# A change to a kernel

A Trainium2 kernel in raw Bass for eight cores. Each change is traced through the code before it is run; then its result is given, and at the end why.

## The inputs

From the reference program:

~~~python
kernel_name = 'mk_seq_postln_d1_jaxref_1024_2b0b7f'
~~~

The reference program's inputs, by name, type and shape, before any split over the cores:

~~~text
L0_attn_x: float32 [4, 4096, 1024]
L0_attn_W_in: float32 [1024, 3072]
L0_attn_b_in: float32 [3072]
L0_attn_k0: float32 [1, 1024, 128]
L0_attn_k1: float32 [1, 1024, 128]
L0_attn_gamma: float32 [1024]
L0_attn_beta: float32 [1024]
L0_attn_W_out: float32 [1024, 1024]
L0_attn_b_out: float32 [1024]
L0_ffn_norm1_w: float32 [1024]
L0_ffn_w1: float32 [4096, 1024]
L0_ffn_act_scale: float32 [1]
L0_ffn_act_bias: float32 [1]
L0_ffn_norm2_w: float32 [4096]
L0_ffn_w2: float32 [1024, 4096]
~~~

## The kernel

This version passes the check below. Parts that the changes do not touch are left out, as marked.

~~~python
import numpy as np
import ml_dtypes
import concourse.bass as bass
import concourse.mybir as mybir
from concourse.bass_utils import run_bass_kernel_spmd
F32 = mybir.dt.float32
BF16 = mybir.dt.bfloat16
F16 = mybir.dt.float16
F8 = mybir.dt.float8e4
OP = mybir.AluOpType
ACT = mybir.ActivationFunctionType
AX = mybir.AxisListType.X
BFnp = ml_dtypes.bfloat16
D = 1024
OPROJ = 3072
HID = 4096
KS = 128
TILE = 128
NHALO = 2
NT = 16
NALL = NHALO + NT
NWELEM = float(HID * D)
_TRIG_NAMES = ("wf1a", "wf1b", "wf2a", "wf2b", "winv1", "nwinv1", "winv2",
               "mc", "mi", "mb")
def _phase_pair(phase_int, sgn):
    P = np.mod(phase_int, 256).astype(np.int64)
    S = np.asarray(sgn, np.float64).copy()
    quarter = (P % 64 == 0)
    v0 = np.select([P == 0, P == 64, P == 128, P == 192], [0.0, 1.0, 0.0, -1.0])
    S = np.where(quarter, S * v0, S)
    P = np.where(quarter, 64, P)
    return P.astype(np.float32), S.astype(np.float32)
def _host_consts():
    N = 256
# ... lines 35 to 37 left out
    def put(name, phase, sgn):
        P, S = _phase_pair(phase, np.broadcast_to(np.asarray(sgn, np.float64),
                                                  P0.shape))
        c["P_" + name] = P
        c["SGN_" + name] = S
# ... lines 43 to 51 left out
    fr = np.arange(128)[:, None]
# ... lines 53 to 75 left out
_CONST_SPECS = (("trig_p", [128, 1280], BF16), ("trig_s", [128, 1280], BF16),
                ("ones_sq", [128, 128], F32))
_ENGS = ("tensor", "vector", "scalar", "gpsimd", "sync")
_DMA_LANES = {"DS": 12, "DQ": 12}
_SEMS = (("T", "V", "S", "Q")
         + tuple(f"DS{i}" for i in range(_DMA_LANES["DS"]))
         + tuple(f"DQ{i}" for i in range(_DMA_LANES["DQ"])))
_INC = {"tensor": "T", "vector": "V", "scalar": "S", "gpsimd": "Q"}
class Sch:
    def __init__(self):
        self.ops = {e: [] for e in _ENGS}
        self.cnt = {s: 0 for s in _SEMS}
        self.lane = {"DS": 0, "DQ": 0}
    @staticmethod
    def _flat(toks):
        out = []
        def rec(d):
            if not d:
                return
            if isinstance(d, tuple) and len(d) == 2 and isinstance(d[0], str):
                out.append(d)
                return
            for x in d:
                rec(x)
        rec(tuple(toks))
        return tuple(out)
    def op(self, eng, fn, after=(), inc=True):
        sem = _INC[eng] if inc else None
        if sem:
            self.cnt[sem] += 1
        self.ops[eng].append((fn, self._flat(after), sem, 1))
        return (sem, self.cnt[sem]) if sem else None
    def dma(self, eng, out, in_, after=(), **kw):
        q = "DQ" if eng == "gpsimd" else "DS"
        sem = f"{q}{self.lane[q]}"
        self.lane[q] = (self.lane[q] + 1) % _DMA_LANES[q]
        after = self._flat(after)
        if self.cnt[sem] > 0:
            after = after + ((sem, self.cnt[sem]),)
        self.cnt[sem] += 16
        self.ops[eng].append((lambda e: e.dma_start(out=out, in_=in_, **kw), after, sem, 16))
        return (sem, self.cnt[sem])
    def everything(self):
        return tuple((s, v) for s, v in self.cnt.items() if v > 0)
    def replay(self, eng_name, e, sems):
        waited = {}
        for fn, after, sem, by in self.ops[eng_name]:
            need = {}
            for s, v in after:
                if waited.get(s, 0) < v:
                    waited[s] = v
                    need[s] = v
# ... lines 128 to 136 left out
    def __init__(self, nc):
        self.nc = nc
        self.base = (nc.sbuf_base + 31) // 32 * 32
        self.total = nc.sbuf_top - self.base
        self.cur = 0
    def alloc(self, name, shape, dtype):
        per_part = int(np.prod(shape[1:])) * mybir.dt.size(dtype)
        off = (self.cur + 31) // 32 * 32
        self.cur = off + per_part
        assert self.cur <= self.total, \
            f"SBUF arena overflow at {name}: {self.cur} > {self.total}"
        return self.nc.alloc_sbuf_tensor_at(name, shape, dtype,
                                            offset=self.base + off)
def build_nc():
    nc = bass.Bass("TRN2", target_bir_lowering=False)
    dram = {}
    def din(name, shape, dtype=F32):
        dram[name] = nc.dram_tensor(name, shape, dtype, kind="ExternalInput").ap()
        return dram[name]
# ... lines 156 to 163 left out
    W_out = din("W_out", [D, D])
    b_out = din("b_out", [1, D])
    nw1_r = din("nw1_r", [1, D])
    w1_t = din("w1_t", [D, HID])
    as_i = din("as_i", [1, 1])
    ab_i = din("ab_i", [1, 1])
    nw2_r = din("nw2_r", [1, HID])
# ... lines 171 to 173 left out
    out_d = nc.dram_tensor("out", [NT * TILE, D], F32, kind="ExternalOutput").ap()
    sc_xp = nc.dram_tensor("sc_xp", [NT * TILE, D], BF16, kind="Internal").ap()
    ar = Arena(nc)
    A = ar.alloc
    ones_sq = A("ones_sq", [128, 128], F32)
# ... lines 179 to 181 left out
    gamma_s = A("gamma_s", [128, 8], F32)
    beta_s = A("beta_s", [128, 8], F32)
    cc = A("cc", [128, 4], F32)
    asab = A("asab", [128, 2], F32)
# ... lines 186 to 188 left out
    nw1r = A("nw1r", [128, D], BF16)
# ... lines 190 to 192 left out
    bnst = A("bnst", [128, 24], F32)
    ss2 = A("ss2", [128, 4 * NT], F32)
    am2 = A("am2", [128, 4 * NT], F32)
    stg = [A(f"stg{i}", [128, 1024], F32) for i in range(3)]
    o_wq1 = ar.cur
    wq1 = A("wq1", [128, 8 * HID], F8)
    o_wq2 = ar.cur
    wq2a = A("wq2a", [128, 16 * D], F8)
    o_free = ar.cur
    Wg = [A(f"Wg{g}", [128, 8 * D], BF16) for g in range(3)]
    Wo = A("Wo", [128, 8 * D], BF16)
    Ktab = [[A(f"K{k}{n}", [128, D], BF16) for n in "CIB"] for k in range(2)]
    beff = [A(f"beff{g}", [128, D], BF16) for g in range(3)]
    bo = A("bo", [128, D], BF16)
    xr = [A(f"xr{i}", [128, D], F32) for i in range(4)]
    xn = [A(f"xn{i}", [128, D], BF16) for i in range(2)]
    xnT = [A(f"xnT{i}", [128, D], BF16) for i in range(3)]
    v_b = [A(f"v{i}", [128, D], BF16) for i in range(2)]
    x1_b = A("x1b", [128, D], BF16)
    x2_b = A("x2b", [128, D], BF16)
    y1 = [A(f"y1_{i}", [128, D], BF16) for i in range(2)]
    y2 = A("y2", [128, D], BF16)
    y2T = A("y2T", [128, D], BF16)
    Pb = [A(f"Pb{i}", [128, D], BF16) for i in range(4)]
    xpo = A("xpo", [128, D], BF16)
    ar.cur = o_wq1
    wst = [A(f"wst{i}", [128, D], F32) for i in range(8)]
    ar.cur = o_wq2
    stg += [A(f"stg{i}", [128, 1024], F32) for i in range(3, 7)]
    ar.cur = o_free + 8 * D * 2
    tg = [A(f"tg{i}", [128, 1280], BF16) for i in range(2)]
    tg += [A(f"tg{i}", [128, 1280], F32) for i in range(2, 5)]
    ar.cur = o_free
    wq2b = A("wq2b", [128, 16 * D], F8)
    nw2r = A("nw2r", [128, HID], BF16)
    t1 = A("t1", [128, D], F32)
    sqj = A("sqj", [128, D], BF16)
    xq1 = A("xq1", [128, D], BF16)
    xq1T = [A(f"xq1T{i}", [128, D], BF16) for i in range(2)]
    r1s = [A(f"r1s{i}", [128, D], F32) for i in range(2)]
    t2f = [A(f"t2f{i}", [128, D], F32) for i in range(4)]
    q16 = [A(f"q16{i}", [128, D], F16) for i in range(2)]
    xq2o = [A(f"xq2o{i}", [128, D], BF16) for i in range(2)]
    xq2T = [A(f"xq2T{i}", [128, D], BF16) for i in range(4)]
    xp_t = [A(f"xp{i}", [128, D], BF16) for i in range(3)]
    out_t = A("outb", [128, D], F32)
    sch = Sch()
    op, dma = sch.op, sch.dma
    from contextlib import ExitStack
    ctx = ExitStack()
    ps = [ctx.enter_context(nc.psum_tensor(f"ps{i}", [128, 1024], F32)) for i in range(4)]
    sems = {s: ctx.enter_context(nc.semaphore("sem_" + s)) for s in _SEMS}
    free = {}
    F = free.get
    turn = [0, 1, 2]
    def rot():
        i = turn.pop(0)
        turn.append(i)
        return i, F(f"ps{i}")
    def half(i, h):
        return ps[i][:, h * 512:(h + 1) * 512]
    def act(out, in_, func, after=(), **kw):
        return op("scalar", lambda e: e.activation(out, in_, func, **kw), after)
    def tt(out, a, b, o, after=()):
        return op("vector", lambda e: e.tensor_tensor(out, a, b, o), after)
    def ts(out, a, s1, s2, o0, o1=None, after=()):
        if o1 is None:
            return op("vector", lambda e: e.tensor_scalar(out, a, s1, None, o0), after)
        return op("vector", lambda e: e.tensor_scalar(out, a, s1, s2, o0, o1), after)
    def stt(out, a, s, b, o0, o1, after=()):
        return op("vector", lambda e: e.scalar_tensor_tensor(out, a, s, b, o0, o1), after)
    def table(sid, after=()):
        op("scalar", lambda e: e.add_instruction(mybir.InstLoadActFuncSet(
            name=nc.get_next_instruction_name(), act_func_set_id=sid, ins=[], outs=[])),
           after, inc=False)
# ... lines 268 to 271 left out
        if sin_set is None and ACT.Sin in fs:
# ... lines 273 to 276 left out
    MAGIC = 12582912.0
# ... lines 278 to 281 left out
    def xsrc(j):
        return x_halo[j * TILE:(j + 1) * TILE, :] if j < NHALO else \
            x_own[(j - NHALO) * TILE:(j - NHALO + 1) * TILE, :]
    tok_x, tok_ln1, tok_xn, tok_xnT, tok_xadd = {}, {}, {}, {}, {}
    tok_v, tok_x1, tok_x2, tok_y1, tok_y2, tok_y2T = {}, {}, {}, {}, {}, {}
    tok_r, tok_ln2, tok_st, out_ps = {}, {}, {}, {}
    def xload(j):
        tok_x[j] = dma("sync", xr[j % 4][:], xsrc(j), (F(f"xr{j % 4}"),))
    xload(0)
    tok_bt = dma("sync", beta_s[:], beta_t)
    tok_ones = dma("sync", ones_sq[:], dram["c_ones_sq"])
    tok_gm = dma("sync", gamma_s[:], gamma_t)
    tok_tp = dma("sync", tg[0][:], dram["c_trig_p"])
    tok_bin = [dma("sync", stg[g][0:1, :], b_in[:, g * D:(g + 1) * D]) for g in range(3)]
# ... lines 296 to 299 left out
    tok_wst = [None] * 24
    def wst_load(p, after=()):
        g, c = divmod(p, 8)
        tok_wst[p] = dma("gpsimd", wst[p % 8][:],
                         W_in[c * 128:(c + 1) * 128, g * D:(g + 1) * D], after)
# ... lines 305 to 311 left out
    tok_trig = {}
    def trig_steps():
        tP, tS, tA, tB, tC = (t[:] for t in tg)
        k = ts(tA, tP, _chi, None, OP.mult, after=(tok_tp,))
        yield
        k = stt(tB, tP, _clo, tA, OP.mult, OP.add, (k,))
        yield
        k = ts(tA, tP, 128.5, None, OP.is_gt, after=(k,))
        yield
        k = stt(tC, tA, -_thi, tB, OP.mult, OP.add, (k,))
        yield
        k = stt(tB, tA, -_tlo, tC, OP.mult, OP.add, (k,))
        table(sin_set)
        k = act(tC, tB, ACT.Sin, (k,))
        table(sqrt_set)
        yield
        yield
        tok_trig["k"] = tt(trigk[:], tg[4][:, 896:1280], tg[1][:, 896:1280], OP.mult, (k, tok_ts))
        tok_trig["f"] = tt(trig[:], tg[4][:, 0:896], tg[1][:, 0:896], OP.mult)
        yield
    wf = {n: trig[:, i * 128:(i + 1) * 128] for i, n in enumerate(_TRIG_NAMES[:7])}
    km = [trigk[:, i * 128:(i + 1) * 128] for i in range(3)]
    betab = stg[5]
    tok_bb = None
    for c in range(8):
        tok_bb = ts(betab[:, c * 128:(c + 1) * 128], ones_sq[:], beta_s[:, c:c + 1], None,
                    OP.mult, after=(tok_ones, tok_bt))
    def ln_stats(pre, j, buf, sink, after):
        o = 5 * j
        nmu, var, std, rs, nmr = (ln[pre][:, o + i:o + i + 1] for i in range(5))
        a = act(sink[:], buf[:], ACT.Identity, after, scale=-1.0 / (32.0 * D), accum_out=nmu)
        b = act(sink[:], buf[:], ACT.Square, (a,), scale=1.0 / 32.0, bias=nmu, accum_out=var)
        return act(std, var, ACT.Sqrt, (b, tok_c), bias=eps5)
    def ln_tiny(pre, j, tok):
        o = 5 * j
        nmu, var, std, rs, nmr = (ln[pre][:, o + i:o + i + 1] for i in range(5))
        a = op("vector", lambda e: e.reciprocal(rs, std), (tok,))
        return ts(nmr, nmu, rs, 32.0, OP.mult, OP.mult, (a,))
    def ln_norm(pre, j, buf, dst, tok):
        o = 5 * j
        rs, nmr = ln[pre][:, o + 3:o + 4], ln[pre][:, o + 4:o + 5]
        return act(dst[:], buf[:], ACT.Identity, (tok,), scale=rs, bias=nmr)
    def ln1_stats(j):
        t = ln_stats("1", j, xr[j % 4], xn[j % 2], (tok_x[j], F(f"xn{j % 2}")))
        tok_ln1[j] = ln_tiny("1", j, t)
    def ln1_norm(j):
        tok_xn[j] = ln_norm("1", j, xr[j % 4], xn[j % 2], tok_ln1[j])
        if j < NHALO:
            free[f"xr{j % 4}"] = tok_xn[j]
        tok_xnT[j] = dma("sync", xnT[j % 3][:].rearrange("p (j r) -> p j r", j=8), xn[j % 2][:],
                         (tok_xn[j], F(f"xnT{j % 3}")), transpose=True)
        free[f"xn{j % 2}"] = tok_xnT[j]
    tok_wg = [None] * 3
    tok_beff = [None] * 3
    def third(g, pieces):
        i, fr = 3, F("ps3")
        mm = ev = None
        for c in pieces:
            p = g * 8 + c
            for h in range(2):
                mm = op("tensor", (lambda c, p, h: lambda e: e.matmul(
                    half(i, h), betab[:, c * 128:(c + 1) * 128],
                    wst[p % 8][:, h * 512:(h + 1) * 512], start=(c == 0), stop=False,
                    skip_group_check=True))(c, p, h),
                    (tok_wst[p], tok_bb, fr if c == 0 else None), inc=(h == 1))
            ev = ts(Wg[g][:, c * D:(c + 1) * D], wst[p % 8][:], gamma_s[:, c:c + 1], None,
                    OP.mult, after=(tok_wst[p], tok_gm))
            if p + 8 < 24:
                wst_load(p + 8, (mm, ev))
            if g == 0:
                next(trig_gen, None)
        if c == 7:
            for h in range(2):
                mm = op("tensor", (lambda h: lambda e: e.matmul(
                    half(i, h), ones_sq[0:1, :], stg[g][0:1, h * 512:(h + 1) * 512],
                    start=False, stop=True, skip_group_check=True))(h),
                    (tok_bin[g], tok_ones), inc=(h == 1))
            tok_wg[g] = ev
            tok_beff[g] = op("vector", lambda e: e.tensor_copy(beff[g][:], ps[i][:]), (mm,))
            free[f"ps{i}"] = tok_beff[g]
            free[f"stg{g}"] = mm
        if g == 2 and c == 7:
            free["wst"] = (mm, ev)
            free["stg5"] = mm
    tok_K = [None, None]
    def filters(k_):
        ev = None
        for n in range(3):
            i, fr = rot()
            mm = None
            for h in range(2):
                mm = op("tensor", (lambda n, h, i: lambda e: e.matmul(
                    half(i, h), km[n], stg[3 + k_][:, h * 512:(h + 1) * 512],
                    start=True, stop=True))(n, h, i), (fr, tok_trig["k"], tok_kT[k_]), inc=(h == 1))
            ev = act(Ktab[k_][n][:], ps[i][:], ACT.Identity, (mm,))
            free[f"ps{i}"] = ev
        free[f"stg{3 + k_}"] = mm
        tok_K[k_] = ev
    def project(j, g):
        i, fr = rot()
        mm = None
# ... lines 413 to 422 left out
        return i, mm
    def proj_v(j):
        i, mm = project(j, 0)
        if j == NALL - 1:
            free["Wg0"] = mm
        dst = v_b[j % 2]
        t = tt(dst[:], ps[i][:], beff[0][:], OP.add, (mm, tok_beff[0], F(f"v{j % 2}")))
        free[f"ps{i}"] = t
        if j < NHALO:
            t = ts(dst[:], dst[:], hm_s[:, j:j + 1], None, OP.mult, after=(t, tok_hm))
        tok_v[j] = t
    def proj_gate(j, g):
        i, mm = project(j, g)
        dst = (x1_b, x2_b)[g - 1]
        t = tt(dst[:], ps[i][:], beff[g][:], OP.add, (mm, tok_beff[g], F(f"x{g}")))
        free[f"ps{i}"] = t
        (tok_x1, tok_x2)[g - 1][j] = t
    def conv_fwd(k_, prev, cur, tp, tc):
        banks = []
        for a, b in (("wf1a", "wf1b"), ("wf2a", "wf2b")):
            i, fr = rot()
            mm = None
            for h in range(2):
                s = slice(h * 512, (h + 1) * 512)
                op("tensor", (lambda a, i, h, s: lambda e: e.matmul(
                    half(i, h), wf[a], prev[:, s], start=True, stop=False))(a, i, h, s),
                    (fr, tp, tok_trig["f"]), inc=False)
                mm = op("tensor", (lambda b, i, h, s: lambda e: e.matmul(
                    half(i, h), wf[b], cur[:, s], start=False, stop=True))(b, i, h, s),
                    (tc,), inc=(h == 1))
            banks.append((i, mm))
        return banks
    def conv_prod(k_, banks):
        toks = []
        for n, (re, tab) in enumerate(((0, 0), (0, 1), (1, 1), (1, 2))):
            i, mm = banks[re]
            toks.append(tt(Pb[n][:], ps[i][:], Ktab[k_][tab][:], OP.mult,
                           (mm, tok_K[k_], F(f"Pb{n}"))))
            free[f"ps{i}"] = toks[-1]
        return toks
    def conv_inv(toks):
        i, fr = rot()
        mm = None
        for n, w in enumerate(("winv1", "winv2", "nwinv1", "winv2")):
            for h in range(2):
                s = slice(h * 512, (h + 1) * 512)
                mm = op("tensor", (lambda n, w, h, s: lambda e: e.matmul(
                    half(i, h), wf[w], Pb[n][:, s], start=(n == 0), stop=(n == 3),
                    skip_group_check=True))(n, w, h, s),
                    (fr, toks[n]), inc=(n == 3 and h == 1))
        for n in range(4):
            free[f"Pb{n}"] = mm
        return i, mm
    def gate1(j, i, mm):
        tok_y1[j] = tt(y1[j % 2][:], ps[i][:], x1_b[:], OP.mult,
                       (mm, tok_x1[j], F(f"y1_{j % 2}")))
        free[f"ps{i}"] = tok_y1[j]
        free["x1"] = tok_y1[j]
    def gate2(j, i, mm):
        tok_y2[j] = tt(y2[:], ps[i][:], x2_b[:], OP.mult, (mm, tok_x2[j], F("y2")))
        free[f"ps{i}"] = tok_y2[j]
        free["x2"] = tok_y2[j]
        tok_y2T[j] = dma("sync", y2T[:].rearrange("p (j r) -> p j r", j=8), y2[:],
                         (tok_y2[j], F("y2T")), transpose=True)
        free["y2"] = tok_y2T[j]
    def project_out(j):
        i, fr = rot()
        mm = None
        for h in range(2):
            for c in range(8):
                mm = op("tensor", (lambda h, c: lambda e: e.matmul(
                    half(i, h), y2T[:, c * 128:(c + 1) * 128],
                    Wo[:, c * D + h * 512:c * D + (h + 1) * 512],
                    start=(c == 0), stop=(c == 7)))(h, c),
                    (tok_y2T[j], tok_wo, fr) if h == 0 and c == 0 else (),
                    inc=(h == 1 and c == 7))
        free["y2T"] = mm
        out_ps[j] = (i, mm)
    def residual(j):
        i, mm = out_ps[j]
        b = xr[j % 4]
        tok_r[j] = stt(b[:], b[:], 2.0, ps[i][:], OP.mult, OP.add, (mm, tok_xadd[j]))
        free[f"ps{i}"] = tok_r[j]
    def w_piece(w, n):
        if w == 0:
            c, dc = divmod(n, 8)
            return (w1_t[dc * 128:(dc + 1) * 128, c * 1024:(c + 1) * 1024],
                    wq1[:, dc * HID + c * 1024:dc * HID + (c + 1) * 1024])
        return (w2_t[n * 128:(n + 1) * 128, :],
                (wq2a, wq2b)[n // 16][:, (n % 16) * D:(n % 16 + 1) * D])
# ... lines 513 to 521 left out
        jbuf.append(min(may, key=lambda b: max([-1] + [k for k, x in enumerate(jbuf) if x == b])))
    jnext = [None] * 128
    first = []
    seen = {}
    for k_, b_ in enumerate(jbuf):
        if b_ in seen:
# ... lines 528 to 533 left out
    tok_wqd = {}
    tok_scale = [None, None]
    njob = [0]
    def job_load(k_):
        kind, w, n = jobs[k_]
        b = jbuf[k_]
        jload[k_] = dma("gpsimd", stg[b][:], w_piece(w, n)[0], (F(f"stg{b}"),))
    tok_u = {}
    def whole(k_):
        kind, w, n = jobs[k_]
        if kind == "round" and k_ not in tok_u:
            b = stg[jbuf[k_]]
            tok_u[k_] = op("gpsimd", lambda e: e.tensor_scalar(
                b[:], b[:], wq[w][:, 1:2], MAGIC, OP.mult, OP.add), (jload[k_], tok_scale[w]))
    def work(count):
        for k_ in range(njob[0], min(128, njob[0] + count)):
            kind, w, n = jobs[k_]
            b = stg[jbuf[k_]]
            whole(k_)
            if k_ + 1 < 128:
                whole(k_ + 1)
            if kind == "sum":
                t = act(b[:], b[:], ACT.Abs, (jload[k_],), accum_out=wsum[w][:, n:n + 1])
                tok_wsum[w][n] = t
            else:
                dst = w_piece(w, n)[1]
                over = free["wst"] if w == 0 else free["Wg0"] if n >= 16 else None
                t = act(dst, b[:], ACT.Sign, (tok_u[k_], tok_c, over), bias=nmagic,
                        saturate=False)
                tok_wqd[w, n] = t
            free[f"stg{jbuf[k_]}"] = t
            if jnext[k_] is not None:
                job_load(jnext[k_])
        njob[0] = min(128, njob[0] + count)
    def mean_a(w):
        free[f"tot{w}"] = op("vector", lambda e: e.reduce_sum(
            wq[w][:, 0:1], wsum[w][:], axis=AX), tuple(tok_wsum[w]))
    def mean_b(w):
        i, fr = rot()
        mm = op("tensor", lambda e: e.matmul(ps[i][:, 0:1], ones_sq[:], wq[w][:, 0:1],
                                             start=True, stop=True), (fr, free[f"tot{w}"]))
        t = ts(wq[w][:, 2:3], ps[i][:, 0:1], 1.0 / NWELEM, 1e-5, OP.mult, OP.max, (mm,))
        free[f"ps{i}"] = t
        tok_scale[w] = op("vector", lambda e: e.reciprocal(wq[w][:, 1:2], wq[w][:, 2:3]), (t,))
    def step(i, w_a=0, w_b=0, mean=None):
        c2 = NHALO <= i - 1 < NALL
        c1 = 1 <= i < NALL
        if c2:
            f2 = conv_fwd(1, y1[(i - 2) % 2], y1[(i - 1) % 2], tok_y1[i - 2], tok_y1[i - 1])
            free[f"y1_{i % 2}"] = f2[1][1]
        if NHALO <= i - 2 < NALL:
            residual(i - 2)
        if i + 1 < NALL:
            ln1_norm(i + 1)
        if NHALO <= i - 2 < NALL:
            s2 = ln_stats("2", i - 2, xr[(i - 2) % 4], xpo, (tok_r[i - 2], F("xpo")))
        if c2:
            p2 = conv_prod(1, f2)
        if c1:
            proj_gate(i, 1)
        if mean is not None:
            mean_a(mean)
        if c2:
            g2 = conv_inv(p2)
            gate2(i - 1, *g2)
        if NHALO <= i - 2 < NALL:
            tok_ln2[i - 2] = ln_tiny("2", i - 2, s2)
        work(w_a)
        if NHALO <= i - 2 < NALL:
            j = i - 2
            t = ln_norm("2", j, xr[j % 4], xpo, tok_ln2[j])
            free[f"xr{j % 4}"] = t
            if i + 2 < NALL:
                xload(i + 2)
            tok_st[j] = dma("sync", sc_xp[(j - NHALO) * TILE:(j - NHALO + 1) * TILE, :], xpo[:],
                            (t,))
            free["xpo"] = tok_st[j]
        elif 2 <= i + 2:
            xload(i + 2)
        if c1 and i >= NHALO:
            proj_gate(i, 2)
        if c1:
            f1 = conv_fwd(0, v_b[(i - 1) % 2], v_b[i % 2], tok_v[i - 1], tok_v[i])
            free[f"v{(i + 1) % 2}"] = f1[1][1]
            p1 = conv_prod(0, f1)
        if i + 1 < NALL:
            proj_v(i + 1)
        if mean is not None:
            mean_b(mean)
        work(w_b)
        if c1:
            g1 = conv_inv(p1)
            gate1(i, *g1)
        if 0 <= i + 2 < NALL:
            ln1_stats(i + 2)
        if NHALO <= i < NALL:
            j = i
            tok_xadd[j] = op("gpsimd", (lambda j: lambda e: e.tensor_tensor(
                xr[j % 4][:], xr[j % 4][:], bo[:], OP.add))(j), (tok_xn[j], tok_boh))
        if c2:
            project_out(i - 1)
    trig_gen = trig_steps()
    table(sqrt_set)
    ln1_stats(0)
    ln1_norm(0)
    ln1_stats(1)
    third(0, range(8))
    proj_v(0)
    third(1, range(0, 4))
    step(0)
    filters(0)
    third(1, range(4, 8))
    step(1)
    tok_bo = dma("gpsimd", bo[:], b_out[0, :].partition_broadcast(128))
    tok_as = dma("sync", asab[:, 0:1], as_i[0, :].partition_broadcast(128))
    tok_ab = dma("sync", asab[:, 1:2], ab_i[0, :].partition_broadcast(128))
    filters(1)
    third(2, range(8))
    turn.append(3)
    tok_boh = ts(bo[:], bo[:], 0.5, None, OP.mult, after=(tok_bo,))
    tok_wo = tuple(dma("gpsimd", Wo[:, c * D:(c + 1) * D], W_out[c * 128:(c + 1) * 128, :])
                   for c in range(8))
    for k_ in first:
        job_load(k_)
    tok_nw1 = dma("gpsimd", nw1r[:], nw1_r[0, :].partition_broadcast(128))
    done_sum = [False, False]
    for i in range(2, NALL + 2):
        mean = None
        for w, last in ((0, 31), (1, 87)):
            if njob[0] > last and not done_sum[w]:
                mean, done_sum[w] = w, True
        if i <= 15:
            step(i, 3, 5, mean)
        elif i == 16:
            step(i, 0, 5, mean)
        elif i == 17:
            step(i, 3, 4, mean)
        else:
            step(i, 2, 2, mean)
    assert njob[0] == 128 and all(done_sum)
    over = sch.everything()
    tok_nw2 = dma("gpsimd", nw2r[:], nw2_r[0, :].partition_broadcast(128), over)
    wdone = [tuple(tok_wqd[w, n] for n in range(32)) for w in range(2)]
    def col(buf, n, t, i):
        return buf[:, n * t + i:n * t + i + 1]
    def round_to(dst, src, m_col, toks):
        h = n16[0] % 2
        n16[0] += 1
        a = ts(q16[h][:], src, m_col, 1536.0, OP.mult, OP.add, (toks, F(f"q16{h}")))
        free[f"q16{h}"] = b = ts(dst[0][:], q16[h][:], -1536.0, None, OP.add,
                                 after=(a, F(dst[1])))
        return a, b
    def scale_chain(t, pre, ss, amax, n, w, ss_tok, amax_tok):
        std, rs, c, ic, m, kk = (col(ch, 8, 2 * t + pre, i) for i in range(6))
        a = act(std, ss, ACT.Sqrt, (ss_tok, tok_c), scale=1.0 / n, bias=eps8)
        a = op("vector", lambda e: e.reciprocal(rs, std), (a,))
        cts = ts(c, amax, rs, 1e-5, OP.mult, OP.max, (a, amax_tok))
        a = op("vector", lambda e: e.reciprocal(ic, c), (cts,))
        tm = ts(m, ic, rs, 127.0, OP.mult, OP.mult, (a,))
        tk = ts(kk, c, wq[w][:, 2:3], 1.0 / 127.0, OP.mult, OP.mult)
        return {"m": m, "tm": tm, "k": kk, "tk": tk}
    U, Dn = {}, {}
    n16 = [0]
    def xp_load(t):
        U[t] = {"ld": dma("sync", xp_t[t % 3][:], sc_xp[t * TILE:(t + 1) * TILE, :],
                          (F(f"xp{t % 3}"), tok_st[t + NHALO], over if t < 3 else None))}
    def quant1(t):
        d = U[t]
        xp = xp_t[t % 3]
        ss, am = col(stat, 8, t, 0), col(stat, 8, t, 1)
        a = act(sqj[:], xp[:], ACT.Square, (d["ld"], F("sqj")), accum_out=ss)
        free["sqj"] = a
        b = tt(t1[:], xp[:], nw1r[:], OP.mult, (d["ld"], tok_nw1, F("t1")))
        c = op("vector", lambda e: e.reduce_max(am, t1[:], axis=AX, apply_absolute_value=True),
               (b,))
        d.update(scale_chain(t, 0, ss, am, D, 0, a, c))
        free["t1"], q = round_to((xq1, "xq1"), t1[:], d["m"], (d["tm"], b))
        d["xT"] = dma("sync", xq1T[t % 2][:].rearrange("p (j r) -> p j r", j=8), xq1[:],
                      (q, F(f"xq1T{t % 2}")), transpose=True)
        free["xq1"] = d["xT"]
    def up(t, c):
        i = c % 2
        d = U[t]
        mm = None
        for h in range(2):
            for dc in range(8):
                o = dc * HID + c * 1024 + h * 512
                mm = op("tensor", (lambda dc, h, o: lambda e: e.matmul(
                    half(i, h), xq1T[t % 2][:, dc * 128:(dc + 1) * 128], wq1[:, o:o + 512],
                    start=(dc == 0), stop=(dc == 7)))(dc, h, o),
                    (d["xT"], F(f"ps{i}"), wdone[0] if t == 0 and c == 0 else None)
                    if h == 0 and dc == 0 else (), inc=(h == 1 and dc == 7))
        if c == 3:
            free[f"xq1T{t % 2}"] = mm
        r = r1s[c % 2]
        free[f"ps{i}"] = a = act(r[:], ps[i][:], ACT.Relu, (mm, d["tk"]), scale=d["k"])
        a = act(r[:], r[:], ACT.Square, (a,))
        a = act(t2f[c][:], r[:], ACT.Identity, (a, tok_as, tok_ab, F(f"t2f{c}")),
                scale=asab[:, 0:1], bias=asab[:, 1:2])
        a = act(sqj[:], t2f[c][:], ACT.Square, (a, F("sqj")), accum_out=col(ss2, 4, t, c))
        free["sqj"] = a
        b = tt(t2f[c][:], t2f[c][:], nw2r[:, c * 1024:(c + 1) * 1024], OP.mult, (a, tok_nw2))
        m = op("vector", lambda e: e.reduce_max(col(am2, 4, t, c), t2f[c][:], axis=AX,
                                                apply_absolute_value=True), (b,))
        e_ = Dn.setdefault(t, {"ss": [], "t": [], "am": [], "xT": []})
        e_["ss"].append(a)
        e_["t"].append(b)
        e_["am"].append(m)
    def quant2(t):
        d = Dn[t]
        ss, am = col(stat, 8, t, 2), col(stat, 8, t, 3)
        a = op("vector", lambda e: e.reduce_sum(ss, ss2[:, 4 * t:4 * t + 4], axis=AX),
               tuple(d["ss"]))
        b = op("vector", lambda e: e.reduce_max(am, am2[:, 4 * t:4 * t + 4], axis=AX),
               tuple(d["am"]))
        d.update(scale_chain(t, 1, ss, am, HID, 1, a, b))
    def round2(t, c):
        d = Dn[t]
        o = xq2o[c % 2]
        free[f"t2f{c}"], q = round_to((o, f"xq2o{c % 2}"), t2f[c][:], d["m"], (d["tm"], d["t"][c]))
        x = dma("sync", xq2T[c][:].rearrange("p (j r) -> p j r", j=8), o[:],
                (q, F(f"xq2T{c}")), transpose=True)
        free[f"xq2o{c % 2}"] = x
        d["xT"].append(x)
    def down(t, c):
        i = 2 + t % 2
        d = Dn[t]
        mm = None
        for h in range(2):
            for q in range(8):
                n = c * 8 + q
                o = (n % 16) * D + h * 512
                mm = op("tensor", (lambda q, n, h, o: lambda e: e.matmul(
                    half(i, h), xq2T[c][:, q * 128:(q + 1) * 128],
                    (wq2a, wq2b)[n // 16][:, o:o + 512], start=(c == 0 and q == 0),
                    stop=(c == 3 and q == 7), skip_group_check=True))(q, n, h, o),
                    (d["xT"][c], F(f"ps{i}") if c == 0 else None, wdone[1] if t == 0 else None)
                    if h == 0 and q == 0 else (), inc=(h == 1 and q == 7))
        free[f"xq2T{c}"] = mm
        d["mm"] = mm
    def add_stats(t):
        d = Dn[t]
        i = 2 + t % 2
        a = stt(out_t[:], ps[i][:], d["k"], xp_t[t % 3][:], OP.mult, OP.add,
                (d["mm"], d["tk"], F("outb")))
        free[f"ps{i}"] = a
        free[f"xp{t % 3}"] = a
        bs = bnst[:, 12 * (t % 2):12 * (t % 2) + 12]
        for h in range(2):
            b = op("vector", (lambda h: lambda e: e.bn_stats(
                bs[:, h * 6:(h + 1) * 6], out_t[:, h * 512:(h + 1) * 512]))(h), (a,))
        d["mv"] = op("vector", lambda e: e.bn_aggr(mv3[:, 5 * t:5 * t + 2], bs), (b,))
    def norm(t):
        mu, var, std, rs, nmr = (col(mv3, 5, t, i) for i in range(5))
        a = act(std, var, ACT.Sqrt, (Dn[t]["mv"], tok_c), bias=eps5)
        a = op("vector", lambda e: e.reciprocal(rs, std), (a,))
        a = stt(nmr, mu, -1.0, rs, OP.mult, OP.mult, (a,))
        a = act(out_t[:], out_t[:], ACT.Identity, (a,), bias=nmr, scale=rs)
        free["outb"] = dma("sync", out_d[t * TILE:(t + 1) * TILE, :], out_t[:], (a,))
    for b_ in ("sqj", "t1", "q160", "q161", "xq1", "xq1T0", "xq1T1", "t2f0", "t2f1", "t2f2", "t2f3",
               "xq2o0", "xq2o1", "xq2T0", "xq2T1", "xq2T2", "xq2T3", "outb"):
        free[b_] = over
    xp_load(0)
    quant1(0)
    for s in range(NT + 2):
        t, p, o = s, s - 1, s - 2
        if 0 <= p < NT:
            quant2(p)
            for c in range(3):
                round2(p, c)
        if 0 <= o < NT:
            add_stats(o)
        if t + 1 < NT:
            xp_load(t + 1)
        if t < NT:
            up(t, 0)
            up(t, 1)
        if 0 <= o < NT:
            norm(o)
        if 0 <= p < NT:
            down(p, 0)
            round2(p, 3)
        if t + 1 < NT:
            quant1(t + 1)
        if t < NT:
            up(t, 2)
        if 0 <= p < NT:
            down(p, 1)
        if t < NT:
            up(t, 3)
        if 0 <= p < NT:
            down(p, 2)
            down(p, 3)
    final = sch.everything()
    with nc.Block() as block:
        @block.sync
        def _(e):
            sch.replay("sync", e, sems)
            for s, v in final:
                e.wait_ge(sems[s], v)
        @block.tensor
        def _(e):
            sch.replay("tensor", e, sems)
        @block.vector
        def _(e):
            sch.replay("vector", e, sems)
        @block.scalar
        def _(e):
            sch.replay("scalar", e, sems)
        @block.gpsimd
        def _(e):
            sch.replay("gpsimd", e, sems)
    ctx.close()
    return nc
def kernel(L0_attn_x, L0_attn_W_in, L0_attn_b_in, L0_attn_k0, L0_attn_k1,
# ... lines 849 to 852 left out
    B, T, _ = x.shape
# ... lines 854 to 879 left out
    for core in range(8):
# ... lines 881 to 893 left out
    for core in range(8):
# ... lines 895 to 899 left out
~~~

## The check

Each version is built for the chip and then run in the instruction-level simulator with its race detector on. The run must end, and the outputs must be finite and agree with the reference within bounds. A version can fail by a data race, a semaphore race, a deadlock, NaN or inf, wrong values, a read of memory that it has not written, or a refusal by the build. The simulator fills memory that was never written with NaN and refuses most reads of bytes that still belong to an earlier tile.

## Change 1, to the kernel above

~~~diff
--- before.py
+++ after.py
@@ -202,6 +202,7 @@
     Wg = [A(f"Wg{g}", [128, 8 * D], BF16) for g in range(3)]
     Wo = A("Wo", [128, 8 * D], BF16)
     Ktab = [[A(f"K{k}{n}", [128, D], BF16) for n in "CIB"] for k in range(2)]
+    o_beff = ar.cur
     beff = [A(f"beff{g}", [128, D], BF16) for g in range(3)]
     bo = A("bo", [128, D], BF16)
     xr = [A(f"xr{i}", [128, D], F32) for i in range(4)]
@@ -224,17 +225,26 @@
     tg += [A(f"tg{i}", [128, 1280], F32) for i in range(2, 5)]
     ar.cur = o_free
     wq2b = A("wq2b", [128, 16 * D], F8)
-    nw2r = A("nw2r", [128, HID], BF16)
     t1 = A("t1", [128, D], F32)
     sqj = A("sqj", [128, D], BF16)
     xq1 = A("xq1", [128, D], BF16)
-    xq1T = [A(f"xq1T{i}", [128, D], BF16) for i in range(2)]
+    xq1T = [A("xq1T0", [128, D], BF16)]
+    q16 = [A("q160", [128, D], F16)]
+    xp_t = [A(f"xp{i}", [128, D], BF16) for i in range(2)]
+    assert ar.cur == o_free + 16 * D * 2
+    nw2r = A("nw2r", [128, HID], BF16)
+    xp_t.append(A("xp2", [128, D], BF16))
+    xq1T.append(A("xq1T1", [128, D], BF16))
+    q16.append(A("q161", [128, D], F16))
+    xq2o = [A("xq2o0", [128, D], BF16)]
+    assert ar.cur == o_free + 24 * D * 2
+    ar.cur = o_beff
+    t2f = [A(f"t2f{i}", [128, D], F32) for i in range(2)]
+    ar.cur = o_beff + 4 * D * 2 + 2 * D * 4
     r1s = [A(f"r1s{i}", [128, D], F32) for i in range(2)]
-    t2f = [A(f"t2f{i}", [128, D], F32) for i in range(4)]
-    q16 = [A(f"q16{i}", [128, D], F16) for i in range(2)]
-    xq2o = [A(f"xq2o{i}", [128, D], BF16) for i in range(2)]
+    t2f += [A(f"t2f{i}", [128, D], F32) for i in range(2, 4)]
+    xq2o.append(A("xq2o1", [128, D], BF16))
     xq2T = [A(f"xq2T{i}", [128, D], BF16) for i in range(4)]
-    xp_t = [A(f"xp{i}", [128, D], BF16) for i in range(3)]
     out_t = A("outb", [128, D], F32)
     sch = Sch()
     op, dma = sch.op, sch.dma
@@ -244,7 +254,7 @@
     sems = {s: ctx.enter_context(nc.semaphore("sem_" + s)) for s in _SEMS}
     free = {}
     F = free.get
-    turn = [0, 1, 2]
+    turn = [0, 1, 2, 3]
     def rot():
         i = turn.pop(0)
         turn.append(i)
@@ -331,11 +341,6 @@
         yield
     wf = {n: trig[:, i * 128:(i + 1) * 128] for i, n in enumerate(_TRIG_NAMES[:7])}
     km = [trigk[:, i * 128:(i + 1) * 128] for i in range(3)]
-    betab = stg[5]
-    tok_bb = None
-    for c in range(8):
-        tok_bb = ts(betab[:, c * 128:(c + 1) * 128], ones_sq[:], beta_s[:, c:c + 1], None,
-                    OP.mult, after=(tok_ones, tok_bt))
     def ln_stats(pre, j, buf, sink, after):
         o = 5 * j
         nmu, var, std, rs, nmr = (ln[pre][:, o + i:o + i + 1] for i in range(5))
@@ -363,36 +368,42 @@
         free[f"xn{j % 2}"] = tok_xnT[j]
     tok_wg = [None] * 3
     tok_beff = [None] * 3
-    def third(g, pieces):
-        i, fr = 3, F("ps3")
-        mm = ev = None
-        for c in pieces:
+    acc = (stg[5], stg[6], stg[5])
+    def third(g):
+        ev = t = None
+        for c in range(8):
             p = g * 8 + c
-            for h in range(2):
-                mm = op("tensor", (lambda c, p, h: lambda e: e.matmul(
-                    half(i, h), betab[:, c * 128:(c + 1) * 128],
-                    wst[p % 8][:, h * 512:(h + 1) * 512], start=(c == 0), stop=False,
-                    skip_group_check=True))(c, p, h),
-                    (tok_wst[p], tok_bb, fr if c == 0 else None), inc=(h == 1))
-            ev = ts(Wg[g][:, c * D:(c + 1) * D], wst[p % 8][:], gamma_s[:, c:c + 1], None,
-                    OP.mult, after=(tok_wst[p], tok_gm))
+            w = wst[p % 8]
+            ev = act(Wg[g][:, c * D:(c + 1) * D], w[:], ACT.Identity, (tok_wst[p], tok_gm, F("tg")),
+                     scale=gamma_s[:, c:c + 1])
+            if c == 0:
+                t = ts(acc[g][:], w[:], beta_s[:, 0:1], None, OP.mult,
+                       after=(tok_wst[p], tok_bt, free.get(f"acc{g}")))
+            else:
+                t = stt(acc[g][:], w[:], beta_s[:, c:c + 1], acc[g][:], OP.mult, OP.add,
+                        (tok_wst[p], t))
             if p + 8 < 24:
-                wst_load(p + 8, (mm, ev))
+                wst_load(p + 8, (ev, t))
             if g == 0:
                 next(trig_gen, None)
-        if c == 7:
-            for h in range(2):
-                mm = op("tensor", (lambda h: lambda e: e.matmul(
-                    half(i, h), ones_sq[0:1, :], stg[g][0:1, h * 512:(h + 1) * 512],
-                    start=False, stop=True, skip_group_check=True))(h),
-                    (tok_bin[g], tok_ones), inc=(h == 1))
-            tok_wg[g] = ev
-            tok_beff[g] = op("vector", lambda e: e.tensor_copy(beff[g][:], ps[i][:]), (mm,))
-            free[f"ps{i}"] = tok_beff[g]
-            free[f"stg{g}"] = mm
-        if g == 2 and c == 7:
-            free["wst"] = (mm, ev)
-            free["stg5"] = mm
+        i, fr = rot()
+        mm = None
+        for h in range(2):
+            op("tensor", (lambda h: lambda e: e.matmul(
+                half(i, h), ones_sq[:], acc[g][:, h * 512:(h + 1) * 512], start=True, stop=False,
+                skip_group_check=True))(h), (fr, t, tok_ones), inc=False)
+            mm = op("tensor", (lambda h: lambda e: e.matmul(
+                half(i, h), ones_sq[0:1, :], stg[g][0:1, h * 512:(h + 1) * 512],
+                start=False, stop=True, skip_group_check=True))(h), (tok_bin[g],), inc=(h == 1))
+        tok_wg[g] = ev
+        tok_beff[g] = act(beff[g][:], ps[i][:], ACT.Identity, (mm,))
+        free[f"ps{i}"] = tok_beff[g]
+        free[f"stg{g}"] = mm
+        if g == 0:
+            free["acc2"] = mm
+        if g == 2:
+            free["wst"] = (ev, t)
+            free["stg5"] = free["stg6"] = mm
     tok_K = [None, None]
     def filters(k_):
         ev = None
@@ -437,6 +448,8 @@
         t = tt(dst[:], ps[i][:], beff[g][:], OP.add, (mm, tok_beff[g], F(f"x{g}")))
         free[f"ps{i}"] = t
         (tok_x1, tok_x2)[g - 1][j] = t
+        if j == NALL - 1:
+            seam(g, mm, t)
     def conv_fwd(k_, prev, cur, tp, tc):
         banks = []
         for a, b in (("wf1a", "wf1b"), ("wf2a", "wf2b")):
@@ -575,105 +588,8 @@
         t = ts(wq[w][:, 2:3], ps[i][:, 0:1], 1.0 / NWELEM, 1e-5, OP.mult, OP.max, (mm,))
         free[f"ps{i}"] = t
         tok_scale[w] = op("vector", lambda e: e.reciprocal(wq[w][:, 1:2], wq[w][:, 2:3]), (t,))
-    def step(i, w_a=0, w_b=0, mean=None):
-        c2 = NHALO <= i - 1 < NALL
-        c1 = 1 <= i < NALL
-        if c2:
-            f2 = conv_fwd(1, y1[(i - 2) % 2], y1[(i - 1) % 2], tok_y1[i - 2], tok_y1[i - 1])
-            free[f"y1_{i % 2}"] = f2[1][1]
-        if NHALO <= i - 2 < NALL:
-            residual(i - 2)
-        if i + 1 < NALL:
-            ln1_norm(i + 1)
-        if NHALO <= i - 2 < NALL:
-            s2 = ln_stats("2", i - 2, xr[(i - 2) % 4], xpo, (tok_r[i - 2], F("xpo")))
-        if c2:
-            p2 = conv_prod(1, f2)
-        if c1:
-            proj_gate(i, 1)
-        if mean is not None:
-            mean_a(mean)
-        if c2:
-            g2 = conv_inv(p2)
-            gate2(i - 1, *g2)
-        if NHALO <= i - 2 < NALL:
-            tok_ln2[i - 2] = ln_tiny("2", i - 2, s2)
-        work(w_a)
-        if NHALO <= i - 2 < NALL:
-            j = i - 2
-            t = ln_norm("2", j, xr[j % 4], xpo, tok_ln2[j])
-            free[f"xr{j % 4}"] = t
-            if i + 2 < NALL:
-                xload(i + 2)
-            tok_st[j] = dma("sync", sc_xp[(j - NHALO) * TILE:(j - NHALO + 1) * TILE, :], xpo[:],
-                            (t,))
-            free["xpo"] = tok_st[j]
-        elif 2 <= i + 2:
-            xload(i + 2)
-        if c1 and i >= NHALO:
-            proj_gate(i, 2)
-        if c1:
-            f1 = conv_fwd(0, v_b[(i - 1) % 2], v_b[i % 2], tok_v[i - 1], tok_v[i])
-            free[f"v{(i + 1) % 2}"] = f1[1][1]
-            p1 = conv_prod(0, f1)
-        if i + 1 < NALL:
-            proj_v(i + 1)
-        if mean is not None:
-            mean_b(mean)
-        work(w_b)
-        if c1:
-            g1 = conv_inv(p1)
-            gate1(i, *g1)
-        if 0 <= i + 2 < NALL:
-            ln1_stats(i + 2)
-        if NHALO <= i < NALL:
-            j = i
-            tok_xadd[j] = op("gpsimd", (lambda j: lambda e: e.tensor_tensor(
-                xr[j % 4][:], xr[j % 4][:], bo[:], OP.add))(j), (tok_xn[j], tok_boh))
-        if c2:
-            project_out(i - 1)
-    trig_gen = trig_steps()
-    table(sqrt_set)
-    ln1_stats(0)
-    ln1_norm(0)
-    ln1_stats(1)
-    third(0, range(8))
-    proj_v(0)
-    third(1, range(0, 4))
-    step(0)
-    filters(0)
-    third(1, range(4, 8))
-    step(1)
-    tok_bo = dma("gpsimd", bo[:], b_out[0, :].partition_broadcast(128))
-    tok_as = dma("sync", asab[:, 0:1], as_i[0, :].partition_broadcast(128))
-    tok_ab = dma("sync", asab[:, 1:2], ab_i[0, :].partition_broadcast(128))
-    filters(1)
-    third(2, range(8))
-    turn.append(3)
-    tok_boh = ts(bo[:], bo[:], 0.5, None, OP.mult, after=(tok_bo,))
-    tok_wo = tuple(dma("gpsimd", Wo[:, c * D:(c + 1) * D], W_out[c * 128:(c + 1) * 128, :])
-                   for c in range(8))
-    for k_ in first:
-        job_load(k_)
-    tok_nw1 = dma("gpsimd", nw1r[:], nw1_r[0, :].partition_broadcast(128))
-    done_sum = [False, False]
-    for i in range(2, NALL + 2):
-        mean = None
-        for w, last in ((0, 31), (1, 87)):
-            if njob[0] > last and not done_sum[w]:
-                mean, done_sum[w] = w, True
-        if i <= 15:
-            step(i, 3, 5, mean)
-        elif i == 16:
-            step(i, 0, 5, mean)
-        elif i == 17:
-            step(i, 3, 4, mean)
-        else:
-            step(i, 2, 2, mean)
-    assert njob[0] == 128 and all(done_sum)
-    over = sch.everything()
-    tok_nw2 = dma("gpsimd", nw2r[:], nw2_r[0, :].partition_broadcast(128), over)
-    wdone = [tuple(tok_wqd[w, n] for n in range(32)) for w in range(2)]
+    def wdone(w):
+        return tuple(tok_wqd[w, n] for n in range(32))
     def col(buf, n, t, i):
         return buf[:, n * t + i:n * t + i + 1]
     def round_to(dst, src, m_col, toks):
@@ -692,11 +608,12 @@
         tm = ts(m, ic, rs, 127.0, OP.mult, OP.mult, (a,))
         tk = ts(kk, c, wq[w][:, 2:3], 1.0 / 127.0, OP.mult, OP.mult)
         return {"m": m, "tm": tm, "k": kk, "tk": tk}
+    tok_nw2 = []
     U, Dn = {}, {}
     n16 = [0]
     def xp_load(t):
         U[t] = {"ld": dma("sync", xp_t[t % 3][:], sc_xp[t * TILE:(t + 1) * TILE, :],
-                          (F(f"xp{t % 3}"), tok_st[t + NHALO], over if t < 3 else None))}
+                          (F(f"xp{t % 3}"), tok_st[t + NHALO]))}
     def quant1(t):
         d = U[t]
         xp = xp_t[t % 3]
@@ -711,8 +628,7 @@
         d["xT"] = dma("sync", xq1T[t % 2][:].rearrange("p (j r) -> p j r", j=8), xq1[:],
                       (q, F(f"xq1T{t % 2}")), transpose=True)
         free["xq1"] = d["xT"]
-    def up(t, c):
-        i = c % 2
+    def up(t, c, i):
         d = U[t]
         mm = None
         for h in range(2):
@@ -721,18 +637,19 @@
                 mm = op("tensor", (lambda dc, h, o: lambda e: e.matmul(
                     half(i, h), xq1T[t % 2][:, dc * 128:(dc + 1) * 128], wq1[:, o:o + 512],
                     start=(dc == 0), stop=(dc == 7)))(dc, h, o),
-                    (d["xT"], F(f"ps{i}"), wdone[0] if t == 0 and c == 0 else None)
+                    (d["xT"], F(f"ps{i}"), wdone(0) if t == 0 and c == 0 else None)
                     if h == 0 and dc == 0 else (), inc=(h == 1 and dc == 7))
         if c == 3:
             free[f"xq1T{t % 2}"] = mm
         r = r1s[c % 2]
-        free[f"ps{i}"] = a = act(r[:], ps[i][:], ACT.Relu, (mm, d["tk"]), scale=d["k"])
+        free[f"ps{i}"] = a = act(r[:], ps[i][:], ACT.Relu, (mm, d["tk"], F(f"r1s{c % 2}")),
+                                 scale=d["k"])
         a = act(r[:], r[:], ACT.Square, (a,))
         a = act(t2f[c][:], r[:], ACT.Identity, (a, tok_as, tok_ab, F(f"t2f{c}")),
                 scale=asab[:, 0:1], bias=asab[:, 1:2])
         a = act(sqj[:], t2f[c][:], ACT.Square, (a, F("sqj")), accum_out=col(ss2, 4, t, c))
         free["sqj"] = a
-        b = tt(t2f[c][:], t2f[c][:], nw2r[:, c * 1024:(c + 1) * 1024], OP.mult, (a, tok_nw2))
+        b = tt(t2f[c][:], t2f[c][:], nw2r[:, c * 1024:(c + 1) * 1024], OP.mult, (a, tok_nw2[0]))
         m = op("vector", lambda e: e.reduce_max(col(am2, 4, t, c), t2f[c][:], axis=AX,
                                                 apply_absolute_value=True), (b,))
         e_ = Dn.setdefault(t, {"ss": [], "t": [], "am": [], "xT": []})
@@ -767,7 +684,7 @@
                     half(i, h), xq2T[c][:, q * 128:(q + 1) * 128],
                     (wq2a, wq2b)[n // 16][:, o:o + 512], start=(c == 0 and q == 0),
                     stop=(c == 3 and q == 7), skip_group_check=True))(q, n, h, o),
-                    (d["xT"][c], F(f"ps{i}") if c == 0 else None, wdone[1] if t == 0 else None)
+                    (d["xT"][c], F(f"ps{i}") if c == 0 else None, wdone(1) if t == 0 else None)
                     if h == 0 and q == 0 else (), inc=(h == 1 and q == 7))
         free[f"xq2T{c}"] = mm
         d["mm"] = mm
@@ -790,12 +707,129 @@
         a = stt(nmr, mu, -1.0, rs, OP.mult, OP.mult, (a,))
         a = act(out_t[:], out_t[:], ACT.Identity, (a,), bias=nmr, scale=rs)
         free["outb"] = dma("sync", out_d[t * TILE:(t + 1) * TILE, :], out_t[:], (a,))
-    for b_ in ("sqj", "t1", "q160", "q161", "xq1", "xq1T0", "xq1T1", "t2f0", "t2f1", "t2f2", "t2f3",
-               "xq2o0", "xq2o1", "xq2T0", "xq2T1", "xq2T2", "xq2T3", "outb"):
-        free[b_] = over
-    xp_load(0)
-    quant1(0)
-    for s in range(NT + 2):
+    def seam(g, mm, t):
+        for b in (("t1", "sqj", "xq1", "xq1T0", "q160", "xp0", "xp1") if g == 1 else
+                  ("nw2r", "xp2", "xq1T1", "q161", "xq2o0")):
+            free[b] = mm
+        if g == 1:
+            free["r1s0"], free["r1s1"] = F("xr2"), F("xr3")
+        else:
+            tok_nw2.append(dma("gpsimd", nw2r[:], nw2_r[0, :].partition_broadcast(128), (mm,)))
+            free["t2f0"] = free["t2f1"] = (t, tok_xadd[NALL - 1])
+            free["t2f2"] = (F("xn0"), F("xn1"))
+            free["t2f3"] = (F("xnT0"), F("xnT1"))
+            free["xq2o1"] = F("xnT2")
+    def step(i, w_a=0, w_b=0, mean=None):
+        c2 = NHALO <= i - 1 < NALL
+        c1 = 1 <= i < NALL
+        if c2:
+            f2 = conv_fwd(1, y1[(i - 2) % 2], y1[(i - 1) % 2], tok_y1[i - 2], tok_y1[i - 1])
+            free[f"y1_{i % 2}"] = f2[1][1]
+        if NHALO <= i - 2 < NALL:
+            residual(i - 2)
+        if i + 1 < NALL:
+            ln1_norm(i + 1)
+        if NHALO <= i - 2 < NALL:
+            s2 = ln_stats("2", i - 2, xr[(i - 2) % 4], xpo, (tok_r[i - 2], F("xpo")))
+        if c2:
+            p2 = conv_prod(1, f2)
+        if c1:
+            proj_gate(i, 1)
+        if mean is not None:
+            mean_a(mean)
+        if i == NALL:
+            up(0, 1, rot()[0])
+            quant1(1)
+        if c2:
+            g2 = conv_inv(p2)
+            gate2(i - 1, *g2)
+        if NHALO <= i - 2 < NALL:
+            tok_ln2[i - 2] = ln_tiny("2", i - 2, s2)
+        work(w_a)
+        if i == NALL - 1:
+            xp_load(0)
+            xp_load(1)
+            quant1(0)
+        if i == NALL:
+            up(0, 2, rot()[0])
+            up(0, 3, rot()[0])
+        if NHALO <= i - 2 < NALL:
+            j = i - 2
+            t = ln_norm("2", j, xr[j % 4], xpo, tok_ln2[j])
+            free[f"xr{j % 4}"] = t
+            if i + 2 < NALL:
+                xload(i + 2)
+            tok_st[j] = dma("sync", sc_xp[(j - NHALO) * TILE:(j - NHALO + 1) * TILE, :], xpo[:],
+                            (t,))
+            free["xpo"] = tok_st[j]
+        elif 2 <= i + 2:
+            xload(i + 2)
+        if c1 and i >= NHALO:
+            proj_gate(i, 2)
+        if c1:
+            f1 = conv_fwd(0, v_b[(i - 1) % 2], v_b[i % 2], tok_v[i - 1], tok_v[i])
+            free[f"v{(i + 1) % 2}"] = free["v"] = f1[1][1]
+            p1 = conv_prod(0, f1)
+        if i + 1 < NALL:
+            proj_v(i + 1)
+        elif i == NALL - 1:
+            up(0, 0, rot()[0])
+        if mean is not None:
+            mean_b(mean)
+        work(w_b)
+        if c1:
+            g1 = conv_inv(p1)
+            gate1(i, *g1)
+        if 0 <= i + 2 < NALL:
+            ln1_stats(i + 2)
+        for j in ((2, 3) if i == 2 else (i + 1,) if 2 < i + 1 < NALL and i > 2 else ()):
+            tok_xadd[j] = op("gpsimd", (lambda j: lambda e: e.tensor_tensor(
+                xr[j % 4][:], xr[j % 4][:], bo[:], OP.add))(j), (tok_xn[j], tok_boh))
+        if c2:
+            project_out(i - 1)
+    trig_gen = trig_steps()
+    table(sqrt_set)
+    ln1_stats(0)
+    ln1_norm(0)
+    ln1_stats(1)
+    third(0)
+    free["tg"] = tok_trig["f"]
+    filters(0)
+    filters(1)
+    proj_v(0)
+    third(1)
+    step(0)
+    step(1)
+    tok_bo = dma("gpsimd", bo[:], b_out[0, :].partition_broadcast(128))
+    tok_as = dma("sync", asab[:, 0:1], as_i[0, :].partition_broadcast(128))
+    tok_ab = dma("sync", asab[:, 1:2], ab_i[0, :].partition_broadcast(128))
+    third(2)
+    tok_boh = ts(bo[:], bo[:], 0.5, None, OP.mult, after=(tok_bo,))
+    tok_wo = tuple(dma("gpsimd", Wo[:, c * D:(c + 1) * D], W_out[c * 128:(c + 1) * 128, :])
+                   for c in range(8))
+    for k_ in first:
+        job_load(k_)
+    tok_nw1 = dma("gpsimd", nw1r[:], nw1_r[0, :].partition_broadcast(128))
+    done_sum = [False, False]
+    for i in range(2, NALL + 2):
+        mean = None
+        for w, last in ((0, 31), (1, 87)):
+            if njob[0] > last and not done_sum[w]:
+                mean, done_sum[w] = w, True
+        if i <= 15:
+            step(i, 3, 5, mean)
+        elif i == 16:
+            step(i, 0, 8, mean)
+        elif i == 17:
+            step(i, 4, 4, mean)
+        else:
+            step(i, 0, 0, mean)
+    assert njob[0] == 128 and all(done_sum)
+    for c in range(2):
+        free[f"xq2T{c}"] = free["v"]
+    free["xq2T2"], free["xq2T3"] = free["x1"], free["x2"]
+    free["outb"] = (F("y1_0"), F("y1_1"))
+    for s in range(1, NT + 2):
         t, p, o = s, s - 1, s - 2
         if 0 <= p < NT:
             quant2(p)
@@ -806,8 +840,8 @@
         if t + 1 < NT:
             xp_load(t + 1)
         if t < NT:
-            up(t, 0)
-            up(t, 1)
+            up(t, 0, 0)
+            up(t, 1, 1)
         if 0 <= o < NT:
             norm(o)
         if 0 <= p < NT:
@@ -816,11 +850,11 @@
         if t + 1 < NT:
             quant1(t + 1)
         if t < NT:
-            up(t, 2)
+            up(t, 2, 0)
         if 0 <= p < NT:
             down(p, 1)
         if t < NT:
-            up(t, 3)
+            up(t, 3, 1)
         if 0 <= p < NT:
             down(p, 2)
             down(p, 3)
~~~

### Trace

**1. The diff, hunk by hunk.**
- Arena: `t1, sqj, xq1, xq1T0, q160, xp0, xp1` move to Wg1's bytes, and `nw2r, xp2, xq1T1, q161, xq2o0` to Wg2's. `t2f, r1s, xq2o1, xq2T, outb` go over beff, bo, xr, xn, xnT, v, x1, x2 and y1.
- `turn` starts with four PSUM tensors. `betab` goes.
- `third(g)`: ScalarE writes Wg, VectorE accumulates beta·W in stg5/stg6, and two matmuls per half finish the sum.
- `proj_gate` calls `seam` at j=17. The global `over` barrier goes.
- `up` takes a bank and waits on r1s. `tok_nw2` becomes a list.
- `step` gains early `xp_load`, `quant1` and `up`. xadd moves one step earlier, job counts change, and the second loop starts at s=1.

**2. Addresses, in KiB from o_free.** Wg0 0–16, Wg1 16–32, Wg2 32–48, Wo 48–64, Ktab 64–76, beff 76–82, bo 82–84, xr 84–100, xn 100–104, xnT 104–110, v 110–114, x1 114–116, x2 116–118, y1 118–122.
New: wq2b 0–16, t1 16–20, sqj –22, xq1 –24, xq1T0 –26, q160 –28, xp0/1 –32. The first assert, 16·D·2 = 32 KiB, holds. Then nw2r 32–40, xp2 –42, xq1T1 –44, q161 –46, xq2o0 –48, so the second assert holds. t2f0/1 take 76–84. The cursor becomes 76+8+8 = 92, giving r1s0 = xr2, r1s1 = xr3, t2f2 = xn0/1, t2f3 = xnT0/1, xq2o1 = xnT2, xq2T = v0, v1, x1, x2, and outb = y1_0/1. The end, 122, is below the first layout's 136, so space is no issue.

**3. `third`: values.** acc[p,n] = Σc beta[c·128+p]·W[c·128+p,n]. `ones_sq[:]` as stationary operand sums over p, giving beta·W on every row; `ones_sq[0:1, :]` with `stg[g][0:1]` adds the bias. Each half is 512 fp32, one bank, so `start=True` clears only its own bank (the Trainium skill's PSUM page). `inc=False` on the first matmul loses nothing, because `mm` comes later and TensorE matmuls complete in program order. No lambda depends on a rebound loop variable: `i`, `g` and `acc` are fixed per call and `h` is bound. The arithmetic stands.

**4. `third`: ordering.** `wst_load(p + 8, (ev, t))` waits for both readers of the slot. stg5 is rewritten at g=2 after `free["acc2"]`, third(0)'s `mm`. stg6 is first written at g=1, and no printed load targets it earlier. Jobs reuse both after g=2's `mm`, a later count on T. `free["wst"] = (ev, t)` covers the last readers on both engines.
Do Wg1 writes, now on ScalarE, hit the trig buffers? tg spans 16–36 KiB, over Wg1 and the start of Wg2. Third(0) calls `next(trig_gen, None)` eight times; the 7th call issues both `tt` and sets `tok_trig["f"]`. `free["tg"]` takes it before third(1), and the act waits `F("tg")`. That VectorE token itself follows Sin. Closed.

**5. filters earlier.** They need `tok_trig["k"]`, set in call 7, and kT in stg3/4, which acc does not touch. `tok_beff` and `tok_wg` become S tokens; the printed consumer `tok_beff[g]` is a generic token. Part of `project` is left out, so its wait on `tok_wg` is not judged.

**6. PSUM rotation.** In a middle step let project_out's tensor be b0. conv_fwd takes b1, b2; residual registers b0 free; conv_prod frees b1, b2; gate 1 takes b3; conv_inv b0; gate 2 b1; conv_fwd b2, b3. No holder is taken before its release token exists. At i=18: conv_fwd b1, b2, `up(0,1)` b3, conv_inv b0, `up(0,2)` b1, `up(0,3)` b2, project_out b3. residual(17) releases that at i=19, before the fixed banks are used. Closed.

**7. Jobs.** Steps 2..15 do 14·8 = 112; step 16 does 8 (120), step 17 4+4 (128); the assert holds. Step 16 still starts jobs ≥112 only after proj_v(17) sets `free["Wg0"]`. At step 17 `wdone(0)` is read after 124 jobs. The job order is left out; wdone would need w=0's rounds among them, and nothing printed suggests otherwise.

**8. xadd earlier.** Step 2 does j=2,3; step i does i+1, to j=17 at step 16. `tok_xn[3]` comes from `ln1_norm(3)` at the top of step 2. The wait on `tok_xn[j]` puts the in-place add after LN1's reads, and residual waits `tok_xadd[j]`. Every j in 2..17 occurs once.

**9. `seam(1)`, step 17.** Bytes 16–32 had PE readers up to `mm`; all seven buffers receive it. r1s0 gets xr2's token, from ln_norm of j=14 at step 16, the last tile there.
Is r1s1 stale? At this point `F("xr3")` is j=11's token; j=15 uses xr3 and its ln_norm comes later in step 17. The first write of r1s1 is `up(0,1)`'s Relu at step 18, on ScalarE, which also runs that ln_norm. In between, `up(0,0)` issues `act(r[:], r[:], ACT.Square, (a,))`, waiting on an S count beyond ln_norm(15). ScalarE is strict FIFO (the Trainium skill's TensorE page), and the explicit wait completes the read. ln_norm in turn follows residual(15) through the stats. The stale token is harmless.

**10. `seam(2)`, step 17.** t2f0/1 wait `(t, tok_xadd[17])`: `t` is VectorE's last beff read, following proj_v(17) and gate 1, and xadd[17] is bo's last reader. t2f2 waits the transposes of tiles 16 and 17 out of xn. t2f3 and xq2o1 take xnT's tokens after `project(17,2)`; where project sets them is left out. nw2r's load waits `mm`, and `tok_nw2[0]` exists before `up(0,0)`, which comes after gate 2.

**11. Remaining overlays.** xq2T0/1 wait `free["v"]`, step 17's last forward matmul over both v tiles. xq2T2 waits gate1(17), xq2T3 gate2(17) from step 18. outb: `F("y1_1")` is step 17's matmul, while y1_1 is read again at step 18; yet `F("y1_0")` is step 18's matmul, and both are waited. Closed.

**12. Early tiles.** xp_load(0), (1) wait `mm` and `tok_st[2]`, `tok_st[3]`. quant1(0) uses q160, quant1(1) uses q161 after seam(2). The loop at s=1 continues with xp_load(2), up(1,…), quant1(2): nothing is skipped or repeated. xp_load(3) follows add_stats(0) at s=2. Every waited token is created earlier in build order, so no wait cycle can form. The transposes all stay on `sync`.

**13. Weighing.** The riskiest new access is the Relu into r1s1 over xr3 with an outdated token; `act(r[:], r[:], ACT.Square, (a,))` in `up(0, 0)` closes it. Every other overlay has a token past its last reader. No fault was found; the doubt left is in the omitted job order and `project`. The forecast is a pass.

Verdict before the run: it passes the check (chance of passing: 85 in 100).

### Result

The version passed the check. It also gave the right result on a Trainium2 chip.

## Why change 1 passed

A near version failed with a data race:

~~~text
RaceCondition: Single-core race (core 0)
WRITE(xp0_131) without proper synchronization with prior op READ(Wg2_71) which is PE instruction #1551, but this WRITE is only synchronized with PE instructions through #1546. The current op is SDMA packets on HWDGE queue of SP (qSPDynamicHW) engines 0,1,2,3,4,5,6,7,8,9,10,11,12,13,14,15 (#77 on engine 0).
Prior Instruction I-2190 :  PE Matmult out=[dt.float32@ps0_set:[[1024, 128], [1, 512]]] in=[dt.bfloat16@Wg2_71_set+4096:[[8192, 128], [1, 512]], dt.bfloat16@xnT2_91_set+512:[[1024, 128], [1, 128]]] start_tensor_calc=False stop_tensor_calc=False tile_size=(128, 128) tile_position=(0, 0) 
[cut]
~~~

From that version to this one:

~~~diff
--- before.py
+++ after.py
@@ -229,10 +229,14 @@
     sqj = A("sqj", [128, D], BF16)
     xq1 = A("xq1", [128, D], BF16)
-    xq1T = [A(f"xq1T{i}", [128, D], BF16) for i in range(2)]
-    q16 = [A(f"q16{i}", [128, D], F16) for i in range(2)]
+    xq1T = [A("xq1T0", [128, D], BF16)]
+    q16 = [A("q160", [128, D], F16)]
+    xp_t = [A(f"xp{i}", [128, D], BF16) for i in range(2)]
     assert ar.cur == o_free + 16 * D * 2
     nw2r = A("nw2r", [128, HID], BF16)
-    xp_t = [A(f"xp{i}", [128, D], BF16) for i in range(3)]
+    xp_t.append(A("xp2", [128, D], BF16))
+    xq1T.append(A("xq1T1", [128, D], BF16))
+    q16.append(A("q161", [128, D], F16))
     xq2o = [A("xq2o0", [128, D], BF16)]
+    assert ar.cur == o_free + 24 * D * 2
     ar.cur = o_beff
     t2f = [A(f"t2f{i}", [128, D], F32) for i in range(2)]
@@ -705,6 +709,6 @@
         free["outb"] = dma("sync", out_d[t * TILE:(t + 1) * TILE, :], out_t[:], (a,))
     def seam(g, mm, t):
-        for b in (("t1", "sqj", "xq1", "xq1T0", "xq1T1", "q160", "q161") if g == 1 else
-                  ("nw2r", "xp0", "xp1", "xp2", "xq2o0")):
+        for b in (("t1", "sqj", "xq1", "xq1T0", "q160", "xp0", "xp1") if g == 1 else
+                  ("nw2r", "xp2", "xq1T1", "q161", "xq2o0")):
             free[b] = mm
         if g == 1:
~~~

The easiest place to break is the early load of the first two tiles. At step 17 the order is `proj_gate(i, 1)`, then `xp_load(0)` and `xp_load(1)`, then `proj_gate(i, 2)`. `xp_load` takes `F(f"xp{t % 3}")` when it is called, so this lookup adds a wait only if `seam` has already set the token. Here xp0 and xp1 lie at 28–32 KiB, in Wg1, and `seam(1, ...)` has already given them the `mm` of the last Wg1 projection. xp2, at 40–42 KiB in Wg2, is first loaded at s=1, after `seam(2, ...)`.

The near version put xp0 at 40–42 KiB, in Wg2, and freed it only in the g=2 branch. `F("xp0")` was then still empty, so the load itself waited only for `tok_st[2]` and for the earlier DMA on its lane, which `dma` always adds; neither follows the Wg2 reads of step 17. The message names the pair: the SP DMA writing `xp0_131` against PE #1551 reading `Wg2_71`, with the wait reaching only #1546. Element offset 4096 is byte 8192, or 40 KiB, the first byte of xp0. `xnT2` fits tile 17 (17 % 3 = 2), so the read is likely `project(17, 2)`, piece c=4.

The deciding rule comes from the code, and the message confirms it: a token looked up before it is set orders nothing.

The trace in hindsight. The forecast was right. Steps 9 and 12 decided it: "all seven buffers receive it" and "wait `mm` and `tok_st[2]`, `tok_st[3]`" close the xp0 and xp1 loads. Step 13 ranked r1s1 as riskiest; the near run shows that the xp loads were at least as fragile. The addresses, the 7th generator call, the 112, 120 and 128 job counts and the step-18 rotation all recount as stated.

Steps 5, 7 and 10 leaned on left-out lines (`project`, the job order); the pass settles those doubts for this version. The result also supports the stale-token argument for r1s1 in step 9.

To carry over. When an overlay lets a load start before the old phase ends, compare the point where its free token is looked up with the point where that token is set, for the bytes the tile now covers. Here moving xp0 and xp1 from Wg2's bytes to Wg1's, and their names to the g=1 branch of `seam`, was enough, because the Wg1 token is set before the load and the Wg2 token after it.
